# A change to a kernel

A Trainium2 kernel in raw Bass. Each change is traced through the code before it is run; then its result is given, and at the end why.

## The inputs

From the reference program:

~~~python
kernel_name = 'mk_xattn_seq_d2_seqx_r8_d480f5'
~~~

The reference program's inputs, by name, type and shape:

~~~text
x: float32 [8, 256, 128]
ctx_1024: float32 [8, 256, 128]
fside_1x16xSxS2_0: float32 [1, 16, 256, 256]
mask_BxSxS2_bk1: bool [8, 256, 256]
mask_BxSxS2_bk0: bool [8, 256, 256]
L0_xattn_attn_2d_bias: float32 [1, 16, 256, 256]
L0_xattn_sa_wq: float32 [128, 128]
L0_xattn_sa_bq: float32 [128]
L0_xattn_sa_wk: float32 [128, 128]
L0_xattn_sa_bk: float32 [128]
L0_xattn_sa_wv: float32 [128, 128]
L0_xattn_sa_bv: float32 [128]
L0_xattn_sa_wo: float32 [128, 128]
L0_xattn_sa_bo: float32 [128]
L0_xattn_sa_g: float32 [128]
L0_xattn_sa_b: float32 [128]
L0_xattn_ca_wq: float32 [128, 128]
L0_xattn_ca_bq: float32 [128]
L0_xattn_ca_wk: float32 [128, 128]
L0_xattn_ca_bk: float32 [128]
L0_xattn_ca_wv: float32 [128, 128]
L0_xattn_ca_bv: float32 [128]
L0_xattn_ca_wo: float32 [128, 128]
L0_xattn_ca_bo: float32 [128]
L0_xattn_ca_g: float32 [128]
L0_xattn_ca_b: float32 [128]
L0_xattn_ff_w1: float32 [128, 512]
L0_xattn_ff_b1: float32 [512]
L0_xattn_ff_w2: float32 [512, 128]
L0_xattn_ff_b2: float32 [128]
L0_xattn_ff_g: float32 [128]
L0_xattn_ff_b: float32 [128]
L1_xattn_qn_w: float32 [128]
L1_xattn_qn_b: float32 [128]
L1_xattn_cn_w: float32 [128]
L1_xattn_cn_b: float32 [128]
L1_xattn_n2_w: float32 [128]
L1_xattn_n2_b: float32 [128]
L1_xattn_q_w: float32 [128, 128]
L1_xattn_kv_w: float32 [128, 256]
L1_xattn_proj_w: float32 [128, 128]
L1_xattn_proj_b: float32 [128]
L1_xattn_fc1_w: float32 [128, 512]
L1_xattn_fc1_b: float32 [512]
L1_xattn_fc2_w: float32 [512, 128]
L1_xattn_fc2_b: float32 [128]
~~~

## The kernel

This version passes the check below. Parts that the changes do not touch are left out, as marked.

~~~python
import concourse.bass as bass
from concourse import mybir
from contextlib import ExitStack
B, S, D, H, F = 8, 256, 128, 16, 512
P = 128
HD = D // H
NT = S // P
HG = 4
NG = H // HG
PARTS = 4
EPS = 1e-5
MASKED = -2.0 ** 100
SCALE = {"A": float(D) ** -0.5, "C": float(D) ** -0.5, "L": float(HD) ** -0.5}
WEIGHTS = ["Aq", "Ak", "Av", "Cq", "Ck", "Cv", "Ao", "Co", "Lq", "Lk", "Lv", "Lo"]
W_FF = {"w1": 12 * D, "w2": 12 * D + F, "fc1": 12 * D + 2 * F, "fc2": 12 * D + 3 * F}
W_COLS = 12 * D + 4 * F
COLUMN = {"Aq": 0, "Ak": 1, "Cq": 2, "Ck": 3, "b1": 4, "fc1_b": 8}
N_COLUMN = 12
VECTORS = ["Av_b", "Cv_b", "Ao_b", "Co_b", "Lo_b", "ln_A_g", "ln_A_b", "ln_C_g", "ln_C_b", "ln_F_g", "ln_F_b",
           "ln_Q_g", "ln_Q_b", "ln_K_g", "ln_K_b", "ln_N_g", "ln_N_b", "ff_b2", "fc2_b"]
LEAD_S, LEAD_M, LEAD_E = 4, 3, 2
S_BANKS, T_BANKS = 3, 2
N_SCORES, N_PROBS = 4, 3
COPY_ON_DVE = (1, 3)
STEPS = {
# ... lines 26 to 30 left out
    "L": {0: [("qk", "C", 1, 0)], 1: [("split", "C", 1, 0)], 2: [("v", "C", 1, 0)], 4: [("fin", "C", 0, 1)],
          5: [("sel", "C", 1, 0)], 6: [("oT", "C", 0, 0), ("resA", "A", 1, 0)], 7: [("sel", "C", 1, 1)],
          8: [("oproj", "C", 0, 0)], 9: [("sel", "C", 1, 2)], 10: [("sel", "C", 1, 3)], 11: [("ffT", "F", 0, 0)],
          12: [("fin", "L", -1, 0)], 13: [("ff1", "F", 0, 0)], 14: [("ff1", "F", 0, 1)]},
    "A": {0: [("ff2", "F", 0, 0)], 1: [("lnK", "K", 0, 0)], 3: [("lnQ", "Q", 0, 0)], 4: [("fin", "L", -1, 1)],
          6: [("oT", "L", -1, 0)], 7: [("lT", "L", 0, 0)], 8: [("oproj", "L", -1, 0)], 9: [("qk", "L", 0, 0)],
          10: [("split", "L", 0, 0), ("v", "L", 0, 0), ("resL", "L", 0, 0)], 12: [("fin", "A", 1, 0), ("maskL", "L", 0, 0)],
          11: [("sel", "L", 0, 0)], 13: [("sel", "L", 0, 1)], 14: [("sel", "L", 0, 2)], 15: [("sel", "L", 0, 3)]},
}
NO_PSUM = ("maskA", "maskL", "resA", "resL", "lnK", "lnQ", "split")
PREPARE = [("qk", 0), ("split", 0), ("v", 0), ("sel", 0), ("sel", 1), ("sel", 2), ("sel", 3)]
def stages(kind, i, h):
    known = isinstance(i, int)
    return [(s, j, i + d, p) for s, j, d, p in STEPS[kind].get(h, []) if not known or 0 <= i + d < B]
def number_stage_banks():
    found, before = {}, [0, 0]
    def segment(uses):
        for n, use in enumerate(uses):
            found[use] = (n % 2, before[n % 2])
            before[n % 2] += 1
    def of(kind, i):
        return [u for h in range(H) for u in stages(kind, i, h) if u[0] not in NO_PSUM]
# ... lines 53 to 57 left out
USES = number_stage_banks()
def two_layers(nc: bass.Bass, t_x, t_xT, t_c, t_cT, t_mask_a, t_mask_l, t_bias_a, t_bias_c, t_weights, t_columns,
               t_vectors, t_select, t_identity, t_out):
    f32, f32r, bf16, u8 = mybir.dt.float32, mybir.dt.float32r, mybir.dt.bfloat16, mybir.dt.uint8
    ALU, ACT = mybir.AluOpType, mybir.ActivationFunctionType
    with ExitStack() as ctx:
        def sb(name, shape, dt=f32):
            return ctx.enter_context(nc.sbuf_tensor(name, shape, dt))
        def bank(name):
            return ctx.enter_context(nc.psum_tensor(name, [P, 512], f32))
        def sem(name):
            return ctx.enter_context(nc.semaphore(name))
        bias = {"A": sb("bias_a", [P, H, NT, S]), "C": sb("bias_c", [P, H, NT, S])}
# ... lines 71 to 90 left out
        identity = sb("identity", [P, P])
# ... lines 92 to 96 left out
        residual = {j: sb(f"residual_{j}", [P, NT, D]) for j in "ACL"}
        summed = sb("summed", [P, NT, D])
        ff_out = sb("ff_out", [P, NT, D])
        normed = {k: sb(f"normed_{k}", [P, NT, D]) for k in "ACFQK"}
        stats = {k: sb(f"stats_{k}", [P, NT, 6]) for k in "ACFQKN"}
        minus_half = sb("minus_half", [P, NT])
        mean_var = {k: sb(f"mean_var_{k}", [P, NT, 2]) for k in "ACFQKN"}
        rstd = {k: sb(f"rstd_{k}", [P, NT]) for k in "ACFQKN"}
        ffT = sb("ffT", [P, S])
        hiddenT = sb("hiddenT", [P, F // P, S])
        lT = sb("lT", [P, 2, S])
        x2 = sb("x2", [P, B, NT, D])
        def vec(name):
            return vectors[:, VECTORS.index(name), :]
        def vec2(name):
            return vectors[:, VECTORS.index(name):VECTORS.index(name) + 1, :].broadcast_to([P, NT, D])
        def weight(name):
            n = WEIGHTS.index(name)
            return weights[:, n * D:(n + 1) * D]
        score_bank = [bank(f"score_bank{n}") for n in range(S_BANKS)]
        turn_bank = [bank(f"turn_bank{n}") for n in range(T_BANKS)]
        head_bank = bank("head_bank")
        stage_bank = [bank(f"stage_bank{n}") for n in range(2)]
# ... lines 120 to 131 left out
        ln_steps = {k: sem(f"ln_steps_{k}") for k in "ACFQKN"}
        ln_done = {k: sem(f"ln_done_{k}") for k in "ACFQKN"}
        mask_ready = {j: sem(f"mask_ready_{j}") for j in "AL"}
        res_ready = {j: sem(f"res_ready_{j}") for j in "AL"}
        rows_turned = sem("rows_turned")
        rows_copied = sem("rows_copied")
        hidden_ready = sem("hidden_ready")
        gelus_ready = sem("gelus_ready")
        out_ready = sem("out_ready")
        results_ready = sem("results_ready")
        constants = sem("constants")
        late_weights = sem("late_weights")
        const_steps = sem("const_steps")
        pads_ready = sem("pads_ready")
        halves_ready = sem("halves_ready")
        bias_in = {j: [sem(f"bias_in_{j}{g}") for g in range(NG)] for j in "AC"}
        load = {n: sem(f"load_{n}") for n in ("xT", "cT", "x", "c", "mask_a", "mask_l")}
        stored = sem("stored")
        LN_STEPS = {k: 3 * NT + (2 if k == "F" else 1) for k in "ACFQKN"}
        LN_PARTS = {k: 4 if k in "AN" else 3 for k in "ACFQKN"}
        def wait(eng, semaphore, value):
            if not isinstance(value, int) or value > 0:
                eng.wait_ge(semaphore, value)
        def settle(eng, value):
            if not isinstance(value, int):
                eng.nop(nofuse=True)
        OFFSET = {(s, j, p): d for kind in "CLA" for u in STEPS[kind].values() for s, j, d, p in u}
        def normalised(eng, k, b, plus=0):
            wait(eng, ln_done[k], b * LN_PARTS[k] + (3 + plus))
        def use_of(stage, job, b, part):
            if isinstance(b, int):
                return USES[(stage, job, b, part)]
            b2 = 2 + OFFSET[(stage, job, part)]
            at, first = USES[(stage, job, b2, part)]
            _, second = USES[(stage, job, b2 + 1, part)]
            return at, b * (second - first) + (first - b2 * (second - first))
        def stage_taken(eng, stage, job, b, part):
            at, before = use_of(stage, job, b, part)
            wait(eng, stage_read[at], before + 1)
        def stage_full(eng, stage, job, b, part):
            at, before = use_of(stage, job, b, part)
            wait(eng, stage_filled[at], before + 1)
            return stage_bank[at], stage_read[at]
        def stage_free(eng, stage, job, b, part):
            at, before = use_of(stage, job, b, part)
            wait(eng, stage_read[at], before)
            return stage_bank[at], stage_filled[at]
        PER = 3 * H
        def times(t, per=1, plus=0):
            i, c = t
            return i * (PER * per) + (c * per + plus)
        def copies(t, on_dve):
            i, c = t
            mine = [h for h in range(HG) if (h in COPY_ON_DVE) == on_dve]
            return i * (PER // HG * len(mine)) + (c // HG * len(mine) + sum(h <= c % HG for h in mine))
        def group(t):
            i, c = t
            return i * (PER // HG) + c // HG
        def fins_before(t):
            i, c = t
            return i * (PER // (H // 2)) + c // (H // 2)
        def later(t, n):
            return t[0], t[1] + n
        def run_jobs(eng, warm, step):
            def slot(kind, i, job, b, t0, prev, nxt):
                for h in range(H):
                    step(h, kind, i, job, b, t0, prev, nxt)
            warm("A", 0, (0, 0))
            slot("first", -1, "A", 0, (0, 0), None, ("C", 0, (0, 16)))
            slot("C", 0, "C", 0, (0, 16), ("A", (0, 0)), None)
            slot("L", 0, None, 0, None, ("C", (0, 16)), None)
            warm("A", 1, (0, 32))
            slot("A", 0, "A", 1, (0, 32), None, ("C", 1, (1, 0)))
            with eng.Fori(1, B - 1) as i:
                slot("C", i, "C", i, (i, 0), ("A", (i, -16)), ("L", i - 1, (i, 16)))
                slot("L", i, "L", i - 1, (i, 16), ("C", (i, 0)), ("A", i + 1, (i, 32)))
                slot("A", i, "A", i + 1, (i, 32), ("L", (i, 16)), ("C", i + 1, (i, 48)))
            z = B - 1
            slot("C", z, "C", z, (z, 0), ("A", (z, -16)), ("L", z - 1, (z, 16)))
            slot("L", z, "L", z - 1, (z, 16), ("C", (z, 0)), None)
            slot("A", z, None, 0, None, ("L", (z, 16)), None)
            warm("L", z, (z, 32))
            slot("L", z + 1, "L", z, (z, 32), None, None)
            slot("A", z + 1, None, 0, None, ("L", (z, 32)), None)
        def ahead(h, lead, job, b, t0, nxt):
            if job is None:
                return None
            if h + lead < H:
                return job, b, h + lead, later(t0, h + lead)
            if nxt is None:
                return None
            return nxt[0], nxt[1], h + lead - H, later(nxt[2], h + lead - H)
        def last_head(use, t0, prev):
            if use[0] != "fin":
                return None
            return later(t0, H // 2 - 1) if use[3] == 0 else later(prev[1], H - 1)
        block = ctx.enter_context(nc.Block())
        @block.sync
        def _(sp):
            for_w = weights[:, 0:6 * D]
            sp.dma_start(xT[:], t_xT[0]).then_inc(load["xT"], 16)
            sp.dma_start(for_w, t_weights[:, 0:6 * D]).then_inc(constants, 16)
            sp.dma_start(columns[:], t_columns).then_inc(constants, 16)
            sp.dma_start(probsT[:, 0, :, :, :].rearrange("p a b c -> p (a b c)"), t_select).then_inc(constants, 16)
            sp.dma_start(identity[:], t_identity).then_inc(constants, 16)
            sp.dma_start(vectors[:], t_vectors.rearrange("(a n) d -> a n d", a=1)
                         .broadcast_to([P, len(VECTORS), D])).then_inc(constants, 16)
            sp.dma_start(mask_a8[:], t_mask_a[0].rearrange("(t p) k -> p t k", p=P)).then_inc(load["mask_a"], 16)
            sp.dma_start(cT[:], t_cT[0]).then_inc(load["cT"], 16)
            for j, source in (("A", t_bias_a), ("C", t_bias_c)):
                for g in range(NG):
                    for h in range(g * HG, g * HG + HG):
                        sp.dma_start(bias[j][:, h, :, :], source[h].rearrange("(t p) k -> p t k", p=P))\
                            .then_inc(bias_in[j][g], 16)
                if j == "A":
                    sp.dma_start(x_tok[:], t_x[0].rearrange("(t p) d -> p t d", p=P)).then_inc(load["x"], 16)
                    sp.dma_start(weights[:, 6 * D:], t_weights[:, 6 * D:]).then_inc(late_weights, 16)
            def load_batch(i, more):
                if more:
                    wait(sp, split_done["C"], i * 2 + 2)
                    settle(sp, i)
                    sp.dma_start(xT[:], t_xT[i + 1]).then_inc(load["xT"], 16)
                    wait(sp, mask_ready["A"], i + 1)
                    settle(sp, i)
                    sp.dma_start(mask_a8[:], t_mask_a[i + 1].rearrange("(t p) k -> p t k", p=P))\
                        .then_inc(load["mask_a"], 16)
                    wait(sp, res_ready["A"], i + 1)
                    settle(sp, i)
                    sp.dma_start(x_tok[:], t_x[i + 1].rearrange("(t p) d -> p t d", p=P)).then_inc(load["x"], 16)
                    wait(sp, heads_ready, group((i, 0) if not isinstance(i, int) or i > 0 else (0, H)) + 1)
                    settle(sp, i)
                    sp.dma_start(cT[:], t_cT[i + 1]).then_inc(load["cT"], 16)
                wait(sp, ln_steps["K"], i * LN_STEPS["K"])
                settle(sp, i)
                sp.dma_start(c_tok[:], t_c[i].rearrange("(t p) d -> p t d", p=P)).then_inc(load["c"], 16)
                wait(sp, mask_ready["L"], i * 1)
                settle(sp, i)
                sp.dma_start(mask_l8[:], t_mask_l[i].rearrange("(t p) k -> p t k", p=P)).then_inc(load["mask_l"], 16)
            load_batch(0, True)
            with sp.Fori(1, B - 1) as i:
                load_batch(i, True)
            load_batch(B - 1, False)
            with sp.Fori(0, B) as b:
                sp.wait_ge(results_ready, b + 1)
                settle(sp, b)
                sp.dma_start(t_out[b].rearrange("(t p) d -> p t d", p=P), x2[:, b, :, :]).then_inc(stored, 16)
            sp.wait_ge(stored, B * 16)
        @block.tensor
        def _(pe):
# ... lines 281 to 299 left out
            def turn(h, t):
                out = turn_bank[h % T_BANKS]
                before = later(t, -T_BANKS)
                wait(pe, copied_dve if before[1] % HG in COPY_ON_DVE else copied_act,
                     copies(before, before[1] % HG in COPY_ON_DVE))
                wait(pe, exps_ready, times(t, NT, NT))
                for qt in range(NT):
                    for kt in range(NT):
                        last = pe.transpose(out[:, kt * S + qt * P:kt * S + (qt + 1) * P],
                                            probs[:, t[1] % N_PROBS, qt, kt * P:(kt + 1) * P], identity[:])
                last.then_inc(turned, 1)
            def weigh_values(job, g, t):
                n = g % 2
                for on_dve in (False, True):
                    wait(pe, copied_dve if on_dve else copied_act, copies(t, on_dve))
                wait(pe, heads_copied, group(t))
                for kt in range(NT):
                    for j in range(HG):
                        last = pe.matmul(head_bank[32 * j:32 * j + HD + 1, n * S:(n + 1) * S],
                                         values[job][:, kt, g * HG + j, :], probsT[:, n, j, kt, :],
                                         start=kt == 0, stop=kt == NT - 1, skip_group_check=True)
                last.then_inc(heads_ready, 1)
            def dense(use, t_fin):
# ... lines 323 to 386 left out
                        for qt in range(NT):
                            last = pe.transpose(out[:, n * S + qt * P:n * S + (qt + 1) * P], normed[k][:, qt, :],
                                                identity[:])
                elif stage == "ffT":
                    for qt in range(NT):
                        last = pe.transpose(out[:, qt * P:(qt + 1) * P], normed["C"][:, qt, :], identity[:])
                elif stage == "ff1":
                    last = hidden(out, "w1", part)
                elif stage == "ff2":
                    last = from_hidden(out, "w2")
                last.then_inc(filled, 1)
            def hidden(out, w, part):
                for n in range(2):
                    at = W_FF[w] + (2 * part + n) * P
                    last = pe.matmul(out[:, n * S:(n + 1) * S], weights[:, at:at + P], ffT[:], start=True, stop=True)
                return last
            def from_hidden(out, w):
                for qt in range(NT):
                    for c in range(F // P):
                        at = W_FF[w] + c * D
                        last = pe.matmul(out[:, qt * D:(qt + 1) * D], hiddenT[:, c, qt * P:(qt + 1) * P],
                                         weights[:, at:at + D], start=c == 0, stop=c == F // P - 1)
                return last
            def warm(job, b, t0):
                for h in range(LEAD_S):
                    scores(job, b, h, later(t0, h))
            def step(h, kind, i, job, b, t0, prev, nxt):
                far = ahead(h, LEAD_S, job, b, t0, nxt)
                if far:
                    scores(*far)
                for use in stages(kind, i, h):
                    dense(use, last_head(use, t0, prev))
                if job:
                    turn(h, later(t0, h))
                if h == 1 and prev:
                    weigh_values(prev[0], NG - 1, later(prev[1], H - 1))
                elif h % HG == 1 and h > 1 and job:
                    g = h // HG - 1
                    weigh_values(job, g, later(t0, g * HG + HG - 1))
            pe.wait_ge(constants, 5 * 16)
            pe.wait_ge(const_steps, 5)
            pe.wait_ge(pads_ready, 3)
            for stage, part in PREPARE:
                dense((stage, "A", 0, part), None)
            run_jobs(pe, warm, step)
            def turn_rows(b):
                normalised(pe, "N", b)
                wait(pe, rows_copied, b)
                for qt in range(NT):
                    last = pe.transpose(score_bank[0][:, qt * P:(qt + 1) * P], normed["A"][:, qt, :], identity[:])
                last.then_inc(rows_turned, 1)
            def feed_forward(b, more):
                wait(pe, rows_copied, b + 1)
                for n in range(2):
                    wait(pe, gelus_ready, b * 2 + (n - 1))
                    hidden(stage_bank[n], "fc1", n).then_inc(hidden_ready, 1)
                if more:
                    turn_rows(b + 1)
                wait(pe, gelus_ready, b * 2 + 2)
                wait(pe, results_ready, b)
                from_hidden(score_bank[1], "fc2").then_inc(out_ready, 1)
            turn_rows(0)
            feed_forward(0, True)
            with pe.Fori(1, B - 1) as b:
                feed_forward(b, True)
            feed_forward(B - 1, False)
        @block.vector
        def _(dve):
            def maximum(job, b, h, t):
                source = score_bank[t[1] % S_BANKS]
                least = neg_max_a if job == "A" else neg_max_cl
                if job in "AC" and isinstance(b, int) and b == 0 and h % HG == 0:
                    dve.wait_ge(bias_in[job][h // HG], HG * 16)
                if job == "L" and h == 0:
                    wait(dve, mask_ready["L"], b + 1)
                wait(dve, scores_ready, times(t, 1, 1))
                wait(dve, exps_ready, times(t, NT, NT - N_SCORES * NT))
                settle(dve, b)
                for qt in range(NT):
                    dve.tensor_tensor_reduce(
                        out=neg_scores[:, t[1] % N_SCORES, qt, :], in0=source[:, qt * S:(qt + 1) * S],
                        in1=mask_l[:, qt, :] if job == "L" else bias[job][:, h, qt, :], scale=-1.0, scalar=3.0e38,
                        op0=ALU.add, op1=ALU.min, accum_out=least[:, qt, h:h + 1]).then_inc(maxima_ready, 1)
            def copy_turned(h, t):
                n = (h // HG) % 2
                wait(dve, turned, times(t, 1, 1))
                wait(dve, heads_ready, group(t) - 1)
                dve.tensor_copy(probsT[:, n, h % HG, :, :].rearrange("p a b -> p (a b)"), turn_bank[h % T_BANKS][:])\
                    .then_inc(copied_dve, 1)
            def layer_norm(k, b, source, first=0):
                done, n = ln_steps[k], b * LN_STEPS[k] + first
                for qt in range(NT):
                    dve.bn_stats(out=stats[k][:, qt, :], in_=source(qt)).then_inc(done, 1)
                for qt in range(NT):
                    dve.wait_ge(done, n + 1 + qt)
                    settle(dve, b)
                    dve.bn_aggr(out=mean_var[k][:, qt, :], in_=stats[k][:, qt, :]).then_inc(done, 1)
                dve.wait_ge(done, n + 2 * NT)
                dve.tensor_scalar(mean_var[k][:, :, 1], mean_var[k][:, :, 1], EPS, None, ALU.add).then_inc(done, 1)
                to = normed["A"] if k == "N" else normed[k]
                for qt in range(NT):
                    dve.scalar_tensor_tensor(out=to[:, qt, :], in0=source(qt), scalar=mean_var[k][:, qt, 0:1],
                                             in1=vec(f"ln_{k}_g"), op0=ALU.subtract, op1=ALU.mult).then_inc(done, 1)
            def dense(use, t_fin):
                stage, job, b, part = use
                if stage == "fin":
# ... lines 493 to 495 left out
                    if job == "A":
                        dve.scalar_tensor_tensor(out=sums[:], in0=neg_max_a[:, :, part * H // 2:(part + 1) * H // 2],
                                                 scalar=-MASKED / 2, in1=rows[:, :, :, HD], op0=ALU.is_lt,
                                                 op1=ALU.mult).then_inc(fin_steps, 1)
                    else:
                        dve.tensor_copy(sums[:], rows[:, :, :, HD]).then_inc(fin_steps, 1)
                    dve.wait_ge(fin_steps, steps + 1)
                    dve.reciprocal(inverse[:], sums[:]).then_inc(fin_steps, 1)
# ... lines 504 to 506 left out
                    dve.tensor_tensor(to, rows[:, :, :, 0:HD], inverse[:].unsqueeze(3).broadcast_to([P, NT, H // 2, HD]),
                                      op=ALU.mult).then_inc(read, 1)
                elif stage == "oproj":
                    source, read = stage_full(dve, *use)
                    rows = source[:, 0:NT * D].rearrange("p (t d) -> p t d", t=NT)
                    if job == "L":
                        wait(dve, res_ready["L"], b + 1)
                        dve.tensor_tensor(x2[:, b, :, :], rows, residual["L"][:], op=ALU.add).then_inc(read, 1)
                    else:
                        if job == "A":
                            wait(dve, res_ready["A"], b + 1)
                        else:
                            normalised(dve, "A", b, 1)
                        dve.tensor_tensor(summed[:], rows, residual[job][:], op=ALU.add).then_inc(read, 1)
                        stage_taken(dve, *use)
                        layer_norm(job, b, lambda qt: summed[:, qt, :])
# ... lines 523 to 528 left out
                elif stage == "sel" and part % 2 == 1:
                    source, read = stage_full(dve, *use)
                    to = (q_stack if part // 2 == 0 else k_stack)[job]
                    dve.tensor_copy(to[:, 2:4, :].rearrange("p g s -> p (g s)"), source[:]).then_inc(read, 1)
                elif stage == "v" and job != "L":
                    source, read = stage_full(dve, *use)
                    dve.tensor_tensor(values[job][:, :, :, 0:HD],
                                      source[:, 0:NT * D].rearrange("p (t h c) -> p t h c", t=NT, h=H),
                                      vec2(job + "v_b").rearrange("p t (h c) -> p t h c", h=H), op=ALU.add)\
                        .then_inc(read, 1)
                elif stage == "ff2":
                    source, read = stage_full(dve, *use)
                    rows = source[:, 0:NT * D].rearrange("p (t d) -> p t d", t=NT)
                    dve.tensor_tensor(ff_out[:], rows, vec2("ff_b2"), op=ALU.add).then_inc(read, 1)
                    stage_taken(dve, *use)
                    normalised(dve, "C", b)
                    dve.scalar_tensor_tensor(out=summed[:], in0=ff_out[:], scalar=0.0, in1=normed["C"][:],
                                             op0=ALU.max, op1=ALU.add).then_inc(ln_steps["F"], 1)
                    dve.wait_ge(ln_steps["F"], b * LN_STEPS["F"] + 1)
                    wait(dve, res_ready["L"], b * 1)
                    layer_norm("F", b, lambda qt: summed[:, qt, :], 1)
# ... lines 550 to 552 left out
                elif stage == "lnK":
                    dve.wait_ge(load["c"], b * 16 + 16)
                    layer_norm("K", b, lambda qt: c_tok[:, qt, :])
            def warm(job, b, t0):
                for h in range(LEAD_M):
                    maximum(job, b, h, later(t0, h))
            def step(h, kind, i, job, b, t0, prev, nxt):
                far = ahead(h, LEAD_M, job, b, t0, nxt)
                if far:
                    maximum(*far)
                if job and h % HG in COPY_ON_DVE:
                    copy_turned(h, later(t0, h))
                for use in stages(kind, i, h):
                    dense(use, last_head(use, t0, prev))
            dve.wait_ge(constants, 5 * 16)
            dve.tensor_copy(select[:].rearrange("p a g c -> p (a g c)"),
                            probsT[:, 0, :, :, :].rearrange("p a b c -> p (a b c)")).then_inc(const_steps, 1)
            dve.tensor_copy(identity16[:], identity[:]).then_inc(const_steps, 1)
            dve.memset(head_bank[:], 0.0).then_inc(const_steps, 1)
            for job in "AC":
                at = COLUMN[job + "q"]
                dve.tensor_scalar(columns[:, at:at + 1], columns[:, at:at + 1], SCALE[job], None, ALU.mult)\
                    .then_inc(const_steps, 1)
            for stage, part in PREPARE:
                dense((stage, "A", 0, part), None)
            run_jobs(dve, warm, step)
            def norm_rows(b):
                wait(dve, rows_copied, b)
                layer_norm("N", b, lambda qt: x2[:, b, qt, :])
            def add_result(b):
                normalised(dve, "N", b, 1)
                wait(dve, out_ready, b + 1)
                dve.tensor_tensor(x2[:, b, :, :], score_bank[1][:, 0:NT * D].rearrange("p (t d) -> p t d", t=NT),
                                  residual["A"][:], op=ALU.add).then_inc(results_ready, 1)
            stage_taken(dve, "oproj", "L", B - 1, 0)
            norm_rows(0)
            norm_rows(1)
            add_result(0)
            with dve.Fori(1, B - 1) as b:
                norm_rows(b + 1)
                add_result(b)
            add_result(B - 1)
        @block.scalar
        def _(act):
            def exponentials(h, t, job):
                least = neg_max_a if job == "A" else neg_max_cl
                wait(act, turned, times(t, 1, 1 - N_PROBS))
                for qt in range(NT):
                    wait(act, maxima_ready, times(t, NT, qt + 1))
                    act.activation(probs[:, t[1] % N_PROBS, qt, :], neg_scores[:, t[1] % N_SCORES, qt, :], ACT.Exp,
                                   bias=least[:, qt, h:h + 1], scale=-1.0).then_inc(exps_ready, 1)
            def copy_turned(h, t):
                n = (h // HG) % 2
                wait(act, turned, times(t, 1, 1))
                wait(act, heads_ready, group(t) - 1)
                act.activation(probsT[:, n, h % HG, :, :].rearrange("p a b -> p (a b)"), turn_bank[h % T_BANKS][:],
                               ACT.Copy).then_inc(copied_act, 1)
            def copy_heads(t, g):
                n = g % 2
                wait(act, heads_ready, group(t) + 1)
                act.activation(headsT[:, g, :], head_bank[:, n * S:(n + 1) * S], ACT.Copy).then_inc(heads_copied, 1)
            def dense(use):
                stage, job, b, part = use
                if stage == "qk":
                    source, read = stage_full(act, *use)
                    if job == "L":
                        act.activation(qk_plain[:, 0, :], source[:, 0:S], ACT.Copy, scale=SCALE[job])
                        act.activation(qk_plain[:, 1, :], source[:, S:2 * S], ACT.Copy).then_inc(read, 1)
                    else:
                        at = COLUMN[job + "q"]
                        act.activation(qk_plain[:, 0, :], source[:, 0:S], ACT.Identity, bias=columns[:, at:at + 1],
                                       scale=SCALE[job])
                        act.activation(qk_plain[:, 1, :], source[:, S:2 * S], ACT.Identity,
                                       bias=columns[:, at + 1:at + 2]).then_inc(read, 1)
                elif stage == "sel" and part % 2 == 0:
                    source, read = stage_full(act, *use)
                    to = (q_stack if part // 2 == 0 else k_stack)[job]
                    act.activation(to[:, 0:2, :].rearrange("p g s -> p (g s)"), source[:], ACT.Copy).then_inc(read, 1)
                elif stage == "v" and job == "L":
                    source, read = stage_full(act, *use)
                    act.activation(values[job][:, :, :, 0:HD],
                                   source[:, 0:NT * D].rearrange("p (t h c) -> p t h c", t=NT, h=H), ACT.Copy)\
                        .then_inc(read, 1)
                elif stage in ("oT", "ffT"):
                    source, read = stage_full(act, *use)
                    act.activation((attendedT if stage == "oT" else ffT)[:], source[:, 0:S], ACT.Copy).then_inc(read, 1)
                elif stage == "lT":
                    source, read = stage_full(act, *use)
                    act.activation(lT[:].rearrange("p a s -> p (a s)"), source[:], ACT.Copy).then_inc(read, 1)
                elif stage == "ff1":
                    source, read = stage_full(act, *use)
                    hidden(source, part, ACT.Relu, "b1").then_inc(read, 1)
            def hidden(source, part, func, bias_name):
                for n in range(2):
                    c = 2 * part + n
                    at = COLUMN[bias_name] + c
                    last = act.activation(hiddenT[:, c, :], source[:, n * S:(n + 1) * S], func,
                                          bias=columns[:, at:at + 1])
                return last
            def warm(job, b, t0):
                for h in range(LEAD_E):
                    exponentials(h, later(t0, h), job)
            def step(h, kind, i, job, b, t0, prev, nxt):
                far = ahead(h, LEAD_E, job, b, t0, nxt)
                if far:
                    exponentials(far[2], far[3], far[0])
                if job and h % HG not in COPY_ON_DVE:
                    copy_turned(h, later(t0, h))
                if h == 2 and prev:
                    copy_heads(later(prev[1], H - 1), NG - 1)
                elif h % HG == 2 and h > 2 and job:
                    copy_heads(later(t0, (h // HG - 1) * HG), h // HG - 1)
                for use in stages(kind, i, h):
                    dense(use)
            act.wait_ge(constants, 5 * 16)
            act.wait_ge(const_steps, 5)
            for stage, part in PREPARE:
                dense((stage, "A", 0, part))
            run_jobs(act, warm, step)
            def copy_rows(b):
                wait(act, rows_turned, b + 1)
                act.activation(ffT[:], score_bank[0][:, 0:S], ACT.Copy).then_inc(rows_copied, 1)
            def gelus(b):
                for n in range(2):
                    wait(act, hidden_ready, b * 2 + (n + 1))
                    hidden(stage_bank[n], n, ACT.Gelu, "fc1_b").then_inc(gelus_ready, 1)
            copy_rows(0)
            gelus(0)
            with act.Fori(1, B) as b:
                copy_rows(b)
                gelus(b)
        @block.gpsimd
        def _(pool):
            def normalise(k, b):
                to = normed["A"] if k == "N" else normed[k]
                n = b * LN_PARTS[k]
                wait(pool, ln_steps[k], b * LN_STEPS[k] + (LN_STEPS[k] - NT))
                pool.tensor_tensor(rstd[k][:], mean_var[k][:, :, 1], minus_half[:], op=ALU.pow).then_inc(ln_done[k], 1)
                wait(pool, ln_done[k], n + 1)
                wait(pool, ln_steps[k], b * LN_STEPS[k] + LN_STEPS[k])
                pool.tensor_tensor(to[:], to[:], rstd[k][:].unsqueeze(2).broadcast_to([P, NT, D]), op=ALU.mult)\
                    .then_inc(ln_done[k], 1)
                wait(pool, ln_done[k], n + 2)
                pool.tensor_tensor(to[:], to[:], vec2(f"ln_{k}_b"), op=ALU.add).then_inc(ln_done[k], 1)
            def dense(use, t_before):
                stage, job, b, part = use
                if stage == "maskA":
                    wait(pool, load["mask_a"], b * 16 + 16)
                    if t_before:
                        wait(pool, scores_ready, times(t_before))
                    settle(pool, b)
                    pool.tensor_scalar(mask_a[:], mask_a8[:], MASKED, None, ALU.mult).then_inc(mask_ready["A"], 1)
                elif stage == "maskL":
                    wait(pool, load["mask_l"], b * 16 + 16)
                    if t_before:
                        wait(pool, maxima_ready, times(t_before, NT))
                    settle(pool, b)
                    pool.tensor_scalar(mask_l[:], mask_l8[:], MASKED, None, ALU.mult).then_inc(mask_ready["L"], 1)
                elif stage == "resA":
                    wait(pool, load["x"], b * 16 + 16)
                    wait(pool, ln_steps["A"], b * LN_STEPS["A"] - 3 * NT)
                    pool.tensor_tensor(residual["A"][:], x_tok[:], vec2("Ao_b"), op=ALU.add).then_inc(res_ready["A"], 1)
                elif stage == "oproj" and job in "AC":
                    normalise(job, b)
                    if job == "A":
                        normalised(pool, "A", b)
                        pool.tensor_tensor(residual["C"][:], normed["A"][:], vec2("Co_b"), op=ALU.add)\
                            .then_inc(ln_done["A"], 1)
                elif stage == "ff2":
                    normalise("F", b)
                elif stage in ("lnQ", "lnK"):
                    normalise(job, b)
                elif stage == "resL":
                    if not isinstance(b, int) or b > 0:
                        stage_taken(pool, "oproj", "L", b - 1, 0)
                    normalised(pool, "F", b)
                    pool.tensor_tensor(residual["L"][:], normed["F"][:], vec2("Lo_b"), op=ALU.add)\
                        .then_inc(res_ready["L"], 1)
            def step(h, kind, i, job, b, t0, prev, nxt):
                for use in stages(kind, i, h):
                    dense(use, later(prev[1], H) if prev else None)
            pool.memset(minus_half[:], -0.5).then_inc(halves_ready, 1)
            pool.wait_ge(halves_ready, 1)
            for job in "ACL":
                pool.memset(values[job][:, :, :, HD:HD + 1], 1.0).then_inc(pads_ready, 1)
            dense(("maskA", "A", 0, 0), None)
            pool.wait_ge(constants, 5 * 16)
            dense(("resA", "A", 0, 0), None)
            run_jobs(pool, lambda *_: None, step)
            def rows(b):
                normalise("N", b)
                wait(pool, results_ready, b)
                pool.tensor_tensor(residual["A"][:], x2[:, b, :, :], vec2("fc2_b"), op=ALU.add)\
                    .then_inc(ln_done["N"], 1)
            rows(0)
            with pool.Fori(1, B) as b:
                rows(b)
def selections():
    import numpy as np
    m = np.zeros((P, PARTS, NG, P), np.float32)
    for g in range(NG):
        for j in range(HG):
            for part in range(PARTS):
                for d in range(HD):
                    row, col = (g * HG + j) * HD + d, 32 * j + HD * part + d
                    m[row, part // 2, g, col] = 1.0
                    m[row, 2 + part % 2, g, col] = 1.0
    return m.reshape(P, PARTS * NG * P)
def kernel(**inputs):
# ... lines 762 to 769 left out
    def by_rows(w):
        return w.reshape(F // P, P, D).transpose(1, 0, 2).reshape(P, F)
# ... lines 772 to 790 left out
    for name in arrays:
        arrays[name] = np.ascontiguousarray(arrays[name])
        args.append(nc.dram_tensor("in_" + name, arrays[name].shape, mybir.dt.from_np(arrays[name].dtype),
                                   kind="ExternalInput").ap())
    args.append(nc.dram_tensor("out", (B, S, D), mybir.dt.float32, kind="ExternalOutput").ap())
# ... lines 796 to 799 left out
~~~

## The check

Each version is built for the chip and then run in the instruction-level simulator with its race detector on. The run must end, and the outputs must be finite and agree with the reference within bounds. A version can fail by a data race, a semaphore race, a deadlock, NaN or inf, wrong values, a read of memory that it has not written, or a refusal by the build. The simulator fills memory that was never written with NaN and refuses most reads of bytes that still belong to an earlier tile.

## Change 1, to the kernel above

~~~diff
--- before.py
+++ after.py
@@ -37,6 +37,7 @@
           10: [("split", "L", 0, 0), ("v", "L", 0, 0), ("resL", "L", 0, 0)], 12: [("fin", "A", 1, 0), ("maskL", "L", 0, 0)],
           11: [("sel", "L", 0, 0)], 13: [("sel", "L", 0, 1)], 14: [("sel", "L", 0, 2)], 15: [("sel", "L", 0, 3)]},
 }
+TICK_AT = {1: 0, 2: 1, 3: 2, 5: 3, 6: 4, 9: 5, 11: 6, 13: 7, 15: 8}
 NO_PSUM = ("maskA", "maskL", "resA", "resL", "lnK", "lnQ", "split")
 PREPARE = [("qk", 0), ("split", 0), ("v", 0), ("sel", 0), ("sel", 1), ("sel", 2), ("sel", 3)]
 def stages(kind, i, h):
@@ -103,7 +104,7 @@
         mean_var = {k: sb(f"mean_var_{k}", [P, NT, 2]) for k in "ACFQKN"}
         rstd = {k: sb(f"rstd_{k}", [P, NT]) for k in "ACFQKN"}
         ffT = sb("ffT", [P, S])
-        hiddenT = sb("hiddenT", [P, F // P, S])
+        hiddenT = sb("hiddenT", [P, 2, F // P, S])
         lT = sb("lT", [P, 2, S])
         x2 = sb("x2", [P, B, NT, D])
         def vec(name):
@@ -147,8 +148,8 @@
         bias_in = {j: [sem(f"bias_in_{j}{g}") for g in range(NG)] for j in "AC"}
         load = {n: sem(f"load_{n}") for n in ("xT", "cT", "x", "c", "mask_a", "mask_l")}
         stored = sem("stored")
-        LN_STEPS = {k: 3 * NT + (2 if k == "F" else 1) for k in "ACFQKN"}
-        LN_PARTS = {k: 4 if k in "AN" else 3 for k in "ACFQKN"}
+        LN_STEPS = {k: 3 * NT + (2 if k == "F" else 1) for k in "ACFQK"} | {"N": 4 * NT + 1}
+        LN_PARTS = {k: 4 if k == "A" else 3 for k in "ACFQK"} | {"N": 2}
         def wait(eng, semaphore, value):
             if not isinstance(value, int) or value > 0:
                 eng.wait_ge(semaphore, value)
@@ -192,7 +193,7 @@
             return i * (PER // (H // 2)) + c // (H // 2)
         def later(t, n):
             return t[0], t[1] + n
-        def run_jobs(eng, warm, step):
+        def run_jobs(eng, warm, step, tick):
             def slot(kind, i, job, b, t0, prev, nxt):
                 for h in range(H):
                     step(h, kind, i, job, b, t0, prev, nxt)
@@ -209,7 +210,10 @@
             z = B - 1
             slot("C", z, "C", z, (z, 0), ("A", (z, -16)), ("L", z - 1, (z, 16)))
             slot("L", z, "L", z - 1, (z, 16), ("C", (z, 0)), None)
-            slot("A", z, None, 0, None, ("L", (z, 16)), None)
+            for h in range(H):
+                step(h, "A", z, None, 0, None, ("L", (z, 16)), None)
+                if h in TICK_AT:
+                    tick(TICK_AT[h])
             warm("L", z, (z, 32))
             slot("L", z + 1, "L", z, (z, 32), None, None)
             slot("A", z + 1, None, 0, None, ("L", (z, 32)), None)
@@ -393,18 +397,18 @@
                 elif stage == "ff1":
                     last = hidden(out, "w1", part)
                 elif stage == "ff2":
-                    last = from_hidden(out, "w2")
+                    last = from_hidden(out, "w2", 0)
                 last.then_inc(filled, 1)
             def hidden(out, w, part):
                 for n in range(2):
                     at = W_FF[w] + (2 * part + n) * P
                     last = pe.matmul(out[:, n * S:(n + 1) * S], weights[:, at:at + P], ffT[:], start=True, stop=True)
                 return last
-            def from_hidden(out, w):
+            def from_hidden(out, w, buffer):
                 for qt in range(NT):
                     for c in range(F // P):
                         at = W_FF[w] + c * D
-                        last = pe.matmul(out[:, qt * D:(qt + 1) * D], hiddenT[:, c, qt * P:(qt + 1) * P],
+                        last = pe.matmul(out[:, qt * D:(qt + 1) * D], hiddenT[:, buffer, c, qt * P:(qt + 1) * P],
                                          weights[:, at:at + D], start=c == 0, stop=c == F // P - 1)
                 return last
             def warm(job, b, t0):
@@ -423,33 +427,36 @@
                 elif h % HG == 1 and h > 1 and job:
                     g = h // HG - 1
                     weigh_values(job, g, later(t0, g * HG + HG - 1))
+            def feed_forward(b, part):
+                if part == 0:
+                    pe.wait_ge(ln_steps["N"], (b + 1) * LN_STEPS["N"])
+                    wait(pe, rows_copied, b)
+                    for qt in range(NT):
+                        last = pe.transpose(score_bank[0][:, qt * P:(qt + 1) * P], normed["A"][:, qt, :], identity[:])
+                    last.then_inc(rows_turned, 1)
+                elif part == 1:
+                    pe.wait_ge(rows_copied, b + 1)
+                    for n in range(2):
+                        wait(pe, gelus_ready, b * 2 + (n - 1))
+                        hidden(turn_bank[n], "fc1", n).then_inc(hidden_ready, 1)
+                else:
+                    pe.wait_ge(gelus_ready, b * 2 + 2)
+                    wait(pe, results_ready, b)
+                    from_hidden(score_bank[1], "fc2", b % 2).then_inc(out_ready, 1)
+            def tick(k):
+                for part in range(3):
+                    if 0 <= k - part < B - 1:
+                        feed_forward(k - part, part)
+                if k == B:
+                    pe.wait_ge(results_ready, B - 1)
             pe.wait_ge(constants, 5 * 16)
             pe.wait_ge(const_steps, 5)
             pe.wait_ge(pads_ready, 3)
             for stage, part in PREPARE:
                 dense((stage, "A", 0, part), None)
-            run_jobs(pe, warm, step)
-            def turn_rows(b):
-                normalised(pe, "N", b)
-                wait(pe, rows_copied, b)
-                for qt in range(NT):
-                    last = pe.transpose(score_bank[0][:, qt * P:(qt + 1) * P], normed["A"][:, qt, :], identity[:])
-                last.then_inc(rows_turned, 1)
-            def feed_forward(b, more):
-                wait(pe, rows_copied, b + 1)
-                for n in range(2):
-                    wait(pe, gelus_ready, b * 2 + (n - 1))
-                    hidden(stage_bank[n], "fc1", n).then_inc(hidden_ready, 1)
-                if more:
-                    turn_rows(b + 1)
-                wait(pe, gelus_ready, b * 2 + 2)
-                wait(pe, results_ready, b)
-                from_hidden(score_bank[1], "fc2").then_inc(out_ready, 1)
-            turn_rows(0)
-            feed_forward(0, True)
-            with pe.Fori(1, B - 1) as b:
-                feed_forward(b, True)
-            feed_forward(B - 1, False)
+            run_jobs(pe, warm, step, tick)
+            for b in range(3):
+                feed_forward(B - 1, b)
         @block.vector
         def _(dve):
             def maximum(job, b, h, t):
@@ -564,6 +571,29 @@
                     copy_turned(h, later(t0, h))
                 for use in stages(kind, i, h):
                     dense(use, last_head(use, t0, prev))
+            def norm_rows(b):
+                if b == B - 1:
+                    stage_taken(dve, "oproj", "L", b, 0)
+                wait(dve, rows_turned, b)
+                layer_norm("N", b, lambda qt: x2[:, b, qt, :])
+                dve.wait_ge(ln_done["N"], b * LN_PARTS["N"] + 1)
+                for qt in range(NT):
+                    dve.wait_ge(ln_steps["N"], b * LN_STEPS["N"] + (2 * NT + 2 + qt))
+                    dve.scalar_tensor_tensor(out=normed["A"][:, qt, :], in0=normed["A"][:, qt, :],
+                                             scalar=rstd["N"][:, qt:qt + 1], in1=vec("ln_N_b"), op0=ALU.mult,
+                                             op1=ALU.add).then_inc(ln_steps["N"], 1)
+            def add_result(b):
+                dve.wait_ge(ln_done["N"], b * LN_PARTS["N"] + 2)
+                dve.wait_ge(out_ready, b + 1)
+                dve.tensor_tensor(x2[:, b, :, :], score_bank[1][:, 0:NT * D].rearrange("p (t d) -> p t d", t=NT),
+                                  x2[:, b, :, :], op=ALU.add).then_inc(results_ready, 1)
+            def tick(k):
+                if k == 0:
+                    norm_rows(0)
+                if k + 1 < B - 1:
+                    norm_rows(k + 1)
+                if 0 <= k - 2 < B - 1:
+                    add_result(k - 2)
             dve.wait_ge(constants, 5 * 16)
             dve.tensor_copy(select[:].rearrange("p a g c -> p (a g c)"),
                             probsT[:, 0, :, :, :].rearrange("p a b c -> p (a b c)")).then_inc(const_steps, 1)
@@ -575,22 +605,8 @@
                     .then_inc(const_steps, 1)
             for stage, part in PREPARE:
                 dense((stage, "A", 0, part), None)
-            run_jobs(dve, warm, step)
-            def norm_rows(b):
-                wait(dve, rows_copied, b)
-                layer_norm("N", b, lambda qt: x2[:, b, qt, :])
-            def add_result(b):
-                normalised(dve, "N", b, 1)
-                wait(dve, out_ready, b + 1)
-                dve.tensor_tensor(x2[:, b, :, :], score_bank[1][:, 0:NT * D].rearrange("p (t d) -> p t d", t=NT),
-                                  residual["A"][:], op=ALU.add).then_inc(results_ready, 1)
-            stage_taken(dve, "oproj", "L", B - 1, 0)
-            norm_rows(0)
-            norm_rows(1)
-            add_result(0)
-            with dve.Fori(1, B - 1) as b:
-                norm_rows(b + 1)
-                add_result(b)
+            run_jobs(dve, warm, step, tick)
+            norm_rows(B - 1)
             add_result(B - 1)
         @block.scalar
         def _(act):
@@ -641,12 +657,12 @@
                     act.activation(lT[:].rearrange("p a s -> p (a s)"), source[:], ACT.Copy).then_inc(read, 1)
                 elif stage == "ff1":
                     source, read = stage_full(act, *use)
-                    hidden(source, part, ACT.Relu, "b1").then_inc(read, 1)
-            def hidden(source, part, func, bias_name):
+                    hidden(source, part, ACT.Relu, "b1", 0).then_inc(read, 1)
+            def hidden(source, part, func, bias_name, buffer):
                 for n in range(2):
                     c = 2 * part + n
                     at = COLUMN[bias_name] + c
-                    last = act.activation(hiddenT[:, c, :], source[:, n * S:(n + 1) * S], func,
+                    last = act.activation(hiddenT[:, buffer, c, :], source[:, n * S:(n + 1) * S], func,
                                           bias=columns[:, at:at + 1])
                 return last
             def warm(job, b, t0):
@@ -664,28 +680,33 @@
                     copy_heads(later(t0, (h // HG - 1) * HG), h // HG - 1)
                 for use in stages(kind, i, h):
                     dense(use)
+            def copy_rows(b):
+                act.wait_ge(rows_turned, b + 1)
+                wait(act, hidden_ready, b * 2)
+                act.activation(ffT[:], score_bank[0][:, 0:S], ACT.Copy).then_inc(rows_copied, 1)
+            def gelus(b):
+                if b == 0:
+                    stage_full(act, "ff2", "F", B - 1, 0)
+                wait(act, out_ready, b - 1)
+                for n in range(2):
+                    act.wait_ge(hidden_ready, b * 2 + (n + 1))
+                    hidden(turn_bank[n], n, ACT.Gelu, "fc1_b", b % 2).then_inc(gelus_ready, 1)
+            def tick(k):
+                if k < B - 1:
+                    copy_rows(k)
+                if 0 <= k - 1 < B - 1:
+                    gelus(k - 1)
             act.wait_ge(constants, 5 * 16)
             act.wait_ge(const_steps, 5)
             for stage, part in PREPARE:
                 dense((stage, "A", 0, part))
-            run_jobs(act, warm, step)
-            def copy_rows(b):
-                wait(act, rows_turned, b + 1)
-                act.activation(ffT[:], score_bank[0][:, 0:S], ACT.Copy).then_inc(rows_copied, 1)
-            def gelus(b):
-                for n in range(2):
-                    wait(act, hidden_ready, b * 2 + (n + 1))
-                    hidden(stage_bank[n], n, ACT.Gelu, "fc1_b").then_inc(gelus_ready, 1)
-            copy_rows(0)
-            gelus(0)
-            with act.Fori(1, B) as b:
-                copy_rows(b)
-                gelus(b)
+            run_jobs(act, warm, step, tick)
+            copy_rows(B - 1)
+            gelus(B - 1)
         @block.gpsimd
         def _(pool):
             def normalise(k, b):
-                to = normed["A"] if k == "N" else normed[k]
-                n = b * LN_PARTS[k]
+                to, n = normed[k], b * LN_PARTS[k]
                 wait(pool, ln_steps[k], b * LN_STEPS[k] + (LN_STEPS[k] - NT))
                 pool.tensor_tensor(rstd[k][:], mean_var[k][:, :, 1], minus_half[:], op=ALU.pow).then_inc(ln_done[k], 1)
                 wait(pool, ln_done[k], n + 1)
@@ -733,20 +754,24 @@
                     dense(use, later(prev[1], H) if prev else None)
             pool.memset(minus_half[:], -0.5).then_inc(halves_ready, 1)
             pool.wait_ge(halves_ready, 1)
+            def rows(b):
+                pool.wait_ge(ln_steps["N"], b * LN_STEPS["N"] + (2 * NT + 1))
+                pool.tensor_tensor(rstd["N"][:], mean_var["N"][:, :, 1], minus_half[:], op=ALU.pow)\
+                    .then_inc(ln_done["N"], 1)
+                pool.wait_ge(ln_steps["N"], b * LN_STEPS["N"] + (3 * NT + 1))
+                pool.tensor_tensor(x2[:, b, :, :], x2[:, b, :, :], vec2("fc2_b"), op=ALU.add).then_inc(ln_done["N"], 1)
+            def tick(k):
+                if k == 0:
+                    rows(0)
+                if k + 1 < B - 1:
+                    rows(k + 1)
             for job in "ACL":
                 pool.memset(values[job][:, :, :, HD:HD + 1], 1.0).then_inc(pads_ready, 1)
             dense(("maskA", "A", 0, 0), None)
             pool.wait_ge(constants, 5 * 16)
             dense(("resA", "A", 0, 0), None)
-            run_jobs(pool, lambda *_: None, step)
-            def rows(b):
-                normalise("N", b)
-                wait(pool, results_ready, b)
-                pool.tensor_tensor(residual["A"][:], x2[:, b, :, :], vec2("fc2_b"), op=ALU.add)\
-                    .then_inc(ln_done["N"], 1)
-            rows(0)
-            with pool.Fori(1, B) as b:
-                rows(b)
+            run_jobs(pool, lambda *_: None, step, tick)
+            rows(B - 1)
 def selections():
     import numpy as np
     m = np.zeros((P, PARTS, NG, P), np.float32)
~~~

### Trace

1. Hunks in order.
- `TICK_AT`: nine ticks at h = 1, 2, 3, 5, 6, 9, 11, 13, 15.
- `hiddenT` gains a buffer axis of 2: 4 KiB more per partition.
- `LN_STEPS["N"]` becomes 4*2+1 = 9; `LN_PARTS["N"]` becomes 2.
- `run_jobs`: the jobless slot "A" at z = 7 interleaves `tick`.
- PE: `feed_forward(b, part)` uses score_bank[0], turn_bank[0..1], score_bank[1]; the old tail is removed.
- DVE: `norm_rows` and `add_result` with rstd in place; the old `stage_taken` for the last job becomes conditional.
- ACT: `copy_rows` and `gelus` over turn_bank and `hiddenT[:, b % 2]`.
- Pool: `rows` computes rstd["N"] and adds fc2_b into x2.

2. Ticks. Tick k on PE runs (k,0), (k-1,1), (k-2,2) for b in 0..6. On DVE, tick 0 runs norm_rows(0), norm_rows(1); tick 4 runs norm_rows(5) and add_result(2); tick 5 runs norm_rows(6) and add_result(3); tick 8 runs add_result(6). Batch 7 follows the jobs.

3. Deadlock? At tick 1, PE (1,0) needs ln_steps N ≥ 18, from DVE tick 0. DVE norm_rows(1) in tick 0 needs rows_turned ≥ 1, from PE (0,0) in tick 0, which needs only 9 steps and no rows_copied. PE (0,1) needs rows_copied ≥ 1, from ACT tick 0. At tick 2, PE (0,2) needs gelus_ready ≥ 2, from ACT tick 1. copy_rows(2) needs hidden_ready ≥ 4, from PE (1,1) in tick 2, which follows (2,0) and does not wait on copy_rows(2). No cycle; last, PE tick 8 waits results_ready ≥ 7 and DVE tick 8 supplies the seventh.

4. Counts in N. layer_norm gives 2 stats, 2 aggr, 1 add, 2 subtract-multiply = 7; the two new multiplies make 9. `rows` waits 5 for the variance and 7 before changing x2, so all reads of x2 by layer_norm are finished. The DVE multiplies wait 6 and 7 plus ln_done ≥ 2b+1. Pool issues the power and the add in order; each Q7 core serves its share in order, so completion counts follow. The next power waits for 5 steps of the next batch, which DVE issues only after rows_turned, itself after all 9 steps of this batch. rstd is safe.

5. Does PE overwrite live banks? At h = 1 `weigh_values` for the previous job waits for all copies of turn_bank by both engines, before tick 0 in PE order. Those copies imply turned, exps and maxima of the last head, so score_bank is free too. On the way out `pe.wait_ge(results_ready, B - 1)` stands before `warm("L", z, ...)`; results_ready 7 follows out_ready 7, which follows the last gelus. Closed.

6. hiddenT and ffT. ff2 of b = 7 reads buffer 0 at h = 0; gelus(0) first does `stage_full(act, "ff2", "F", B - 1, 0)`. gelus(2) reuses buffer 0 with out_ready ≥ 1. ffT was last read by ff1 of batch 7, which ACT has consumed. copy_rows(b) waits hidden_ready ≥ 2b. Closed. `b % 2` is only taken with Python integers.

7. normed["A"]. Batch 7 of oproj C on DVE waited `normalised(dve, "A", b, 1)`, so Pool's reading is over; later batches wait rows_turned. Closed by that line.

8. Who writes x2[:, b] before norm_rows(b)? The writer is DVE itself: `dve.tensor_tensor(x2[:, b, :, :], rows, residual["L"][:], ...).then_inc(read, 1)`. In slot "A" at i = 7, `("oproj", "L", -1, 0)` at h = 8 writes x2[6]. The slot before wrote x2[5].

9. Is x2[5] ordered before norm_rows(5)? resL of b = 6 on Pool does `stage_taken(pool, "oproj", "L", 5, 0)` and then increments res_ready L to 7. ff2 of b = 7 on DVE at h = 0 waits `res_ready["L"], b * 1` = 7. The write is therefore observed before tick 0. Batches 0 to 5 close.

10. Is x2[6] ordered before norm_rows(6)? DVE issues the write at h = 8. At h = 9 its step has job None, so no maximum and no copy; the only use is qk, handled by ACT. Tick 5 follows: `if b == B - 1` is false for b = 6, then `wait(dve, rows_turned, b)` with 6, then `bn_stats` reads x2[:, 6, 0, :].

11. Can rows_turned ≥ 6 carry that order indirectly? The sixth increment is PE (5,0) in tick 5. It waits ln_steps N ≥ 54, the last step of norm_rows(5), issued by DVE at h = 6 before the write. It waits rows_copied ≥ 5, from copy_rows(4). PE order places it after oproj and qk at h = 8 and 9. oproj's fill precedes the DVE write. qk's stage_free waits for its own bank: uses alternate, so with lT, oproj, qk consecutive, qk shares lT's bank, which ACT reads. oproj's stage_read is on the other bank. Parts of PE's dense and DVE's dense are left out, but no printed line waits for the oproj read here.

12. Does the Vector engine order this itself? The Trainium skill's VectorE page says the drain does not make a same-engine read-after-write safe without a semaphore, and reports stale reads. The kernel agrees: summed is followed by `stage_taken(dve, *use)` before layer_norm reads it. The intervening rows_turned wait does not carry this order, as step 11 finds. Among the printed lines, the first observation of oproj L 6 is Pool's resL for b = 7 at h = 10, after tick 5.

13. Remaining places. For b = 7 `stage_taken` is present. add_result waits ln_done 2b+2 for Pool's x2 write and out_ready for the bank. Operands are legal: Pool touches only SBUF, ACT and DVE read PSUM in fp32. The space total cannot be formed; growth is 4 KiB.

14. Weighing: the schedule, counts and banks hold. One access stays uncovered: the bn_stats read of x2[6] after DVE's own write, with no wait on its completion. The race detector should report it as a read-after-write on SBUF. The forecast is a data race; the residual doubt lies in the unseen dense lines.

Verdict before the run: it fails with a data race (chance of passing: 22 in 100).

### Result

The version failed with a data race.

~~~text
RaceCondition: Single-core race (core 0)
READ(x2) without proper synchronization with prior op WRITE(x2) which is DVE instruction #2283, but this READ is only synchronized with DVE instructions through #2281.
Prior Instruction I-4586 : DVE TensorTensor wait:S[res_ready_L]>=7 out=[dt.float32@x2_set+1536:[[2048, 128], [1, 256]]] in=[dt.float32@stage_bank1_set:[[512, 128], [1, 256]], dt.float32@residual_L_set:[[256, 128], [1, 256]]] op=AluOpType.add  update:S[stage_read1]++1
Current Instruction I-4588 : DVE BNStats wait:S[rows_turned]>=6 out=[dt.float32@stats_N_set:[[12, 128], [1, 6]]] in=[dt.float32@x2_set+1536:[[2048, 128], [1, 128]]]  update:S[ln_steps_N]++1
~~~

## Trying a fix

Step 10 found this: I-4586 writes x2 at offset 1536 (batch 6) and increments stage_read1; I-4588 reads it holding only `rows_turned` ≥ 6. The condition `b == B - 1` set it off. Batch 6 needs its own `stage_taken`; batches 0 to 5 close by step 9.

~~~diff
--- before.py
+++ after.py
@@ -573,5 +573,5 @@
                     dense(use, last_head(use, t0, prev))
             def norm_rows(b):
-                if b == B - 1:
+                if b >= B - 2:
                     stage_taken(dve, "oproj", "L", b, 0)
                 wait(dve, rows_turned, b)
~~~

For batch 6 the Vector engine now waits for its own oproj increment before `bn_stats`. That increment stands earlier in its program, so the wait cannot deadlock; `resL` of batch 7 already forms the same count with an integer batch. No buffer or count changes. The remaining risk is a second fault in the later ticks, in the hand-back to `warm` or in batch 7, which this race hid; the printed waits there appear complete. Chance of passing: 86 in 100.

The patched version passed the check.

The run confirms that batch 6 lacked this wait and that, with it, batches 6 and 7 pass under the simulator; the patched version was not run on a chip. The patch cures the fault: it waits for the very increment that marks the write, and batches 0 to 5 gain no wait. The nine ticks and every part of the change stay.

## Why change 1 failed

The deciding rule, from the Trainium skill's VectorE page and the message: a same-engine read-after-write on the Vector engine needs a wait or an explicit drain.

A chip's harm is unclear, not run. The page measured a stale tail after consecutive operations, and here the tail belongs to the second `bn_stats`, with one operation between.

The kernel before the change normalised only after all jobs. There `resL` of batch 7 waited for oproj 6, and oproj 7 waited for that `resL`.

The trace in hindsight. The forecast of a data race was right, and by the reported cause. Steps 10 and 11 decided it, and they hold.

Step 8 is loose: its "slot before" can only mean the earlier "A" slot, at i = 6, since the "L" slot directly before writes no x2. Step 11's bank alternation and step 12's "first observation of oproj L 6" rested partly on the left-out PE dense and numbering lines. The message settles the doubt: `stage_bank1` is the oproj's bank, and no hidden wait orders the pair. Step 12 left out the page's note that one intervening Vector operation also removed the stale read. Step 14 counts one uncovered access; the second `bn_stats` of batch 6 also reads `x2` without a wait on the write. No second fault was named. The patched version confirms under the simulator that the rest of the change holds.

To carry over. When work that ran after a loop is moved between a loop's last steps, check for each trip that the reading engine waits, directly or through another engine's increment, on completion of its own write of that trip's data; a wait kept for only the final trip covers no earlier trip whose write now lies just before its read.
